# A change to a kernel

A Trainium2 kernel in raw Bass. Each change is traced through the code before it is run; then its result is given, and at the end why.

## The inputs

From the reference program:

~~~python
kernel_name = 'mk_seq_postln_d2_jaxref_r8_c25c16'
~~~

The reference program's inputs, by name, type and shape:

~~~text
L0_attn_x: float32 [8, 256, 128]
L0_attn_Wqkv: float32 [128, 384]
L0_attn_bqkv: float32 [384]
L0_attn_Wproj: float32 [128, 128]
L0_attn_bproj: float32 [128]
L0_ffn_W_exp: float32 [128, 512]
L0_ffn_b_exp: float32 [512]
L0_ffn_up_weights: float32 [9, 256, 2, 2]
L0_ffn_up_bias: float32 [512]
L0_ffn_down_weights: float32 [9, 256, 2, 2]
L0_ffn_W_con: float32 [512, 128]
L0_ffn_b_con: float32 [128]
L0_ffn_down_bias: float32 [128]
L1_attn_Wqa: float32 [128, 64]
L1_attn_Wqb: float32 [64, 128]
L1_attn_Wkva: float32 [128, 32]
L1_attn_Wkvb: float32 [32, 64]
L1_attn_Wout: float32 [128, 128]
L1_attn_bout: float32 [128]
L1_ffn_w_gate: int32 [384, 128]
L1_ffn_w_up: int32 [384, 128]
L1_ffn_w_down: int32 [128, 384]
~~~

## The kernel

This version passes the check below. Parts that the changes do not touch are left out, as marked.

~~~python
import numpy as np
import concourse.bass as bass
from concourse import mybir
from contextlib import ExitStack
NB = 8
T = 256
W = 128
P = 128
H = 16
D = W // H
TOK = NB * T
NT = TOK // P
QT = T // P
HU = 512
HC = HU // P
LOW = 7
HS = 384
SC = HS // P
DEQUANT = float(np.float32(1.0 / 127.0))
QLORA, KVLORA, KVH = 64, 32, 4
FT = 512
NF = TOK // FT
FS = FT // P
EPS = 1e-5
SCALE = float(D) ** -0.5
MASKED = -1e30
BATCHES = 2 * NB
HEADS = BATCHES * H
# ... lines 29 to 65 stand in the diff
    return n if rest == 0 and 0 <= n < NF else None
def block_kernel(nc, x_nat, x_t, ones, wqk0, wv0, bqk0, bv0, wproj, bproj, u0, d0, fac_u, fac_d, bfw, bup, bcon, bdown,
# ... lines 68 to 73 left out
    with ctx:
        def sb(name, shape, dt=F32):
            return ctx.enter_context(nc.sbuf_tensor(name, shape, dt))
        def sem(name):
            return ctx.enter_context(nc.semaphore(name))
# ... lines 79 to 88 left out
        down = sb("down", [P, HC, W])
# ... lines 90 to 95 left out
        bhid = sb("bhid", [P, HC])
        bcon_sb = sb("bcon_sb", [P, W])
        bdown_sb = sb("bdown_sb", [P, W])
        wup = sb("wup", [P, HU])
# ... lines 100 to 114 left out
        xt = sb("xt", [P, TOK])
        xb = sb("xb", [P, NT, W])
        qk = sb("qk", [P, 2, 2, T])
        ry = sb("ry", [P, 2, T])
        rs = sb("rs", [P, 2, T])
        QK = sb("QK", [P, QK_RING, GROUPS, 2, T])
        V = sb("V", [P, V_RING, 4, VPAD])
# ... lines 122 to 124 left out
        E = sb("E", [P, E_RING, 4, 2 * T])
        O = sb("O", [P, 2, 2, T])
        rec = sb("rec", [P, 4 * QT * 2, 2])
        at = sb("at", [P, QT, W])
        att = sb("att", [P, T])
        NA, N0, N1 = [{"r": sb(f"r_{k}", [P, n, W]), "stats": sb(f"stats_{k}", [P, n, 6]), "mv": sb(f"mv_{k}", [P, n, 2]),
                       "ve": sb(f"ve_{k}", [P, n]), "nm": sb(f"nm_{k}", [P, n]), "rstd": sb(f"rstd_{k}", [P, n]),
                       "ln": sb(f"ln_{k}", [P, 2, n, W])}
                      for k, n in (("a", QT), ("f", FS), ("g", QT))]
        hid0 = sb("hid0", [P, HC, FT])
        hid1 = sb("hid1", [P, 2, SC, T])
        th = sb("th", [P, 2, T])
        gated = sb("gated", [P, 2, T])
        SM = [ctx.enter_context(nc.psum_tensor(f"SM{i}", [P, 512], F32)) for i in range(S_RING)]
        ST = [ctx.enter_context(nc.psum_tensor(f"ST{i}", [P, 512], F32)) for i in range(S_RING)]
        G = [ctx.enter_context(nc.psum_tensor(f"G{i}", [P, 512], F32)) for i in range(2)]
# ... lines 141 to 147 stand in the diff
        up_ready, wup_ps, wup_ready, bhid_ready = sem("up_ready"), sem("wup_ps"), sem("wup_ready"), sem("bhid_ready")
        wl1_ps, wl1_ready, wf_ready = sem("wl1_ps"), sem("wl1_ready"), sem("wf_ready")
        pool_chain, dve_chain, act_chain = sem("pool_chain"), sem("dve_chain"), sem("act_chain")
        A = {n: sem(f"a_{n}") for n in (
            "qk_ps", "qk_out", "y_out", "rotated", "v_ps", "v_ready", "sm_ps", "max_done", "mt_ps", "mt_ready",
# ... lines 153 to 159 stand in the diff
        ones_in = [sem(f"ones_in{i}") for i in range(QK_RING)]
        m_in = [sem(f"m_in{i}") for i in range(4)]
        swapped = [sem(f"swapped{i}") for i in range(2)]
        stored = [sem(f"stored{i}") for i in range(2)]
        g_bank = {}
# ... lines 165 to 167 left out
        def layer(b):
            return b // NB
# ... lines 170 to 173 left out
        def _(sp):
# ... lines 175 to 178 left out
            late = [(ld["bv"], wproj_sb[:, :], wproj), (ld["bv"], bproj_sb[:, :], over_partitions(bproj)),
# ... lines 180 to 183 left out
            late += [(ld["next"], dst[:, :], over_partitions(src))
                     for dst, src in ((bcon_sb, bcon), (bdown_sb, bdown), (bout_sb, bout))]
            late += [(ld["next"], wout_sb[:, :], wout)]
            late += [(ld["l1"], dst[:, :], src)
# ... lines 188 to 224 stand in the diff
        def _(pe):
            claims = []
            def claim(task, semaphore, value):
                if len(claims) >= 2:
                    pe.wait_ge(*claims[-2])
                bank = G[len(claims) % 2]
                claims.append((semaphore, value))
                g_bank[task] = bank
# ... lines 233 to 239 stand in the diff
                        pe.wait_ge(A["max_done"], m - S_RING + 1)
                rows = slice(STRIP * j, STRIP * j + MAXROW)
                q = QK[rows, b % QK_RING, r, 0, c * P:(c + 1) * P]
                if layer(b) == 0:
                    cols, keys = slice(c * T, (c + 1) * T), slice(0, T)
# ... lines 245 to 251 stand in the diff
                if c == 0:
                    if m % 8 == 0:
                        n = m // 8
                        pe.wait_ge(m_in[n % 4], 16 * (n // 4 + 1))
                    if m % H == 0 and b < QK_RING:
# ... lines 257 to 306 stand in the diff
                        pe.wait_ge(ld["id"], 16)
                    pe.wait_ge(A["max_done"], 8 * (n + 1))
                    for q in range(QT):
                        ins = nc.tensor.transpose(bank[0:8, q * P:(q + 1) * P], mx[:, n % 2, q, :], id32[:, :])
                    ins.then_inc(A["mt_ps"], 1)
                if (b := batch_at(g, AT_T)) is not None:
                    bank = claim(("t", b), A["at_ready"], b + 1)
                    pe.wait_ge(A["o_ready"], 2 * (b + 1))
# ... lines 315 to 340 left out
                        ins = nc.tensor.transpose(bank[:, q * P:(q + 1) * P], NA["ln"][:, b % 2, q, :], id32[:, :])
                    ins.then_inc(A["xt_ps"], 1)
                if (b := batch_at(g, AT_QK)) is not None:
# ... lines 344 to 351 left out
                    else:
                        bank = claim(("qk", b), A["y_out"], b - NB + 1)
                        if b % 2 == 0:
                            pe.wait_ge(F0["xt_ready"], (b - NB) // 2 + 1)
                        if b == NB:
                            pe.wait_ge(wl1_ready, 1)
                    w = wqk_sb if layer(b) == 0 else wl1
# ... lines 359 to 365 stand in the diff
                    x0 = (b % NB) * T
                    for k in range(QT):
# ... lines 368 to 386 stand in the diff
                    for s in range(FS):
# ... lines 388 to 409 stand in the diff
                    bank = claim("bv", bproj_ready, 1)
                    pe.wait_ge(bv_ready, 1)
                    pe.wait_ge(ld["bv"], 32)
                    nc.tensor.matmul(bank[:, 0:W], bv_all[:, :], wproj_sb[:, :], start=True, stop=True).then_inc(bv_ps, 1)
                if g == JOIN:
                    bank = claim("join", wl1_ready, 1)
# ... lines 416 to 441 left out
        def _(act):
            act.dma_start(wqk_sb[:, :, :], wqk0).then_inc(ld["qk"], 16)
            act.dma_start(bqk_sb[:, :], bqk0).then_inc(ld["qk"], 16)
# ... lines 445 to 476 stand in the diff
                        act.wait_ge(m_in[(n - 2) % 4], 16 * ((n - 2) // 4 + 1))
                    act.activation(mt[:, n % 2, :], g_bank["mt", n][0:8, 0:T], ACT.Copy).then_inc(A["mt_ready"], 1)
                if (b := batch_at(g, AT_ATT)) is not None:
# ... lines 480 to 482 left out
                    act.activation(att[:, :], g_bank["att", b][:, 0:T], ACT.Copy).then_inc(A["att_ready"], 1)
# ... lines 484 to 487 left out
                if (b := batch_at(g, AT_QK)) is not None:
                    act.wait_ge(A["qk_ps"], b + 1)
                    if layer(b) == 0:
                        if b >= 2:
                            act.wait_ge(qk_in[(b - 2) % QK_RING], 16 * STRIPS * ((b - 2) // QK_RING + 1))
                        else:
                            act.wait_ge(ld["qk"], 32)
                        for s in range(2):
                            act.activation(qk[:, b % 2, s, :], g_bank["qk", b][:, s * T:(s + 1) * T], ACT.Identity,
                                           bias=bqk_sb[:, s:s + 1]).then_inc(A["qk_out"], 1)
                    else:
                        if b > NB:
# ... lines 500 to 506 stand in the diff
                    elif b == 0:
                        act.wait_ge(v_clean, 3)
# ... lines 509 to 524 stand in the diff
                        .then_inc(wl1_ready, 1)
                for i in range(2):
                    if g == BXU[i]:
                        act.wait_ge(bx_ps, i + 1)
                        act.activation(up[0][:, 2 * i:2 * i + 2, :],
                                       g_bank["bxu", i][:, 0:2 * (W + 1)].rearrange("p (c w) -> p c w", c=2), ACT.Copy).then_inc(bx_out, 1)
# ... lines 531 to 533 left out
                if g == TURN:
                    act.wait_ge(wup_ps, 1)
                    act.activation(wup[:, :], g_bank["turn"][:, :], ACT.Copy).then_inc(wup_ready, 1)
        @block.vector
        def _(dve):
            links = [0]
            def link(ins):
# ... lines 541 to 551 stand in the diff
            dve.wait_ge(v_clean, 1)
            for e in range(2):
                for x in range(2):
                    ones = V[:, :, 2 * x + e, :][:, :, 16 - 7 * e:16 - 7 * e + 8 * VCOL - 15]
                    ins = nc.vector.memset(ones[:, :, 0:8 * VCOL - 15:VCOL], 1.0)
                ins.then_inc(v_clean, 1)
# ... lines 558 to 565 stand in the diff
                    dve.wait_ge(A["sm_ps"], m + 1)
                    if m % 8 == 0 and n >= 2:
                        dve.wait_ge(A["mt_ps"], n - 1)
                    bank = SM[m % S_RING]
                    if layer(b) == 0:
                        ins = nc.vector.tensor_reduce(mx[:, n % 2, :, i], bank[:, :].rearrange("p (q k) -> p q k", q=QT),
                                                      AX.X, ALU.max, negate=True)
                    else:
                        if m == NB * H:
                            dve.wait_ge(ld["rope"], 48)
                        if m >= NB * H + 2:
                            dve.wait_ge(A["max_done"], m - 1)
                        for q, lo, hi in ((1, 0, T), (0, T, T + P)):
                            ins = nc.vector.tensor_tensor_reduce(
# ... lines 580 to 585 stand in the diff
                    link(nc.vector.reciprocal(rec[:, :, :], found[:, :, 2 * D:2 * D + 2]))
                    if b:
                        dve.wait_ge(A["att_ps"], b)
                    nc.vector.tensor_tensor(at[:, :, :].rearrange("p q (x e d) -> p (q x) e d", e=2, d=D),
                                            found[:, :, 0:2 * D].rearrange("p x (e d) -> p x e d", d=D),
                                            rec[:, :, :].unsqueeze(3).broadcast_to([P, 16, 2, D]), ALU.mult).then_inc(A["at_ready"], 1)
                if (b := batch_at(g, AT_PROJ)) is not None:
# ... lines 593 to 595 left out
                    if layer(b) == 1 and b % 2 == 0:
                        dve.wait_ge(F0["xb_ready"], (b - NB) // 2 + 1)
                    if b:
                        dve.wait_ge(A["ln_ready"], b)
                    x0 = QT * (b % NB)
# ... lines 601 to 638 stand in the diff
        @block.gpsimd
        def _(pool):
            links = [0]
            def link(ins):
                links[0] += 1
                ins.then_inc(pool_chain, 1)
                pool.wait_ge(pool_chain, links[0])
            def normalise(N, n, parity, ln_ready):
                nc.gpsimd.tensor_scalar(N["nm"][:, :], N["mv"][:, :, 0], -1.0, 0.0, ALU.mult, ALU.add)
                link(nc.gpsimd.tensor_scalar(N["ve"][:, :], N["mv"][:, :, 1], 1.0, EPS, ALU.mult, ALU.add))
                link(nc.gpsimd.tensor_tensor(N["rstd"][:, :], N["ve"][:, :], half[:, 0:n], ALU.pow))
                for s in range(n):
                    ins = nc.gpsimd.tensor_scalar(N["ln"][:, parity, s, :], N["r"][:, s, :], N["nm"][:, s:s + 1],
                                                  N["rstd"][:, s:s + 1], ALU.add, ALU.mult)
                ins.then_inc(ln_ready, 1)
            def paths(i):
                for s in range(1, LOW):
# ... lines 656 to 658 left out
                    src = (facs if s == 1 else path)[i][:, :, old]
                    pattern = "p c (b l) -> p c b l" if i == 0 else "p c (l b) -> p c l b"
                    wide = src.unsqueeze(2 + i).broadcast_to([P, HC, 2, n] if i == 0 else [P, HC, n, 2])
                    ins = nc.gpsimd.tensor_tensor(path[i][:, :, new].rearrange(pattern, b=2), wide,
# ... lines 663 to 666 left out
            def mix(src, dst, c, stage, n, done):
# ... lines 668 to 671 left out
                pairs = (slice(0, HC, 2), slice(1, HC, 2)) if stage == 0 else (slice(0, 2), slice(2, HC))
                for here, there in (pairs, pairs[::-1]):
                    ins = nc.gpsimd.tensor_tensor(other[:, here, 0:n], src[:, there], weight(1, here), ALU.mult)
                link(ins)
                ins = nc.gpsimd.tensor_tensor(dst, own[:, :, 0:n], other[:, :, 0:n], ALU.add)
                ins.then_inc(done, 1)
# ... lines 678 to 697 stand in the diff
                if (b := batch_at(g, AT_LN)) is not None:
                    if b == 0:
                        pool.wait_ge(half_ready, 1)
                    pool.wait_ge(A["var_ready"], b + 1)
                    if b >= 2:
                        pool.wait_ge(A["xt_ps"], b - 1)
                    normalise(NA, QT, b % 2, A["ln_ready"])
                    pool.wait_ge(A["ln_ready"], b + 1)
                    dst, src = xb[:, QT * (b % NB):QT * (b % NB + 1), :], NA["ln"][:, b % 2, :, :]
                    if layer(b) == 0:
                        if b == 0:
                            pool.wait_ge(bnext_ready, 1)
                        nc.gpsimd.tensor_tensor(dst, src, bcon_sb[:, :].unsqueeze(1).broadcast_to([P, QT, W]), ALU.add)\
                            .then_inc(A["xb_ready"], 1)
# ... lines 712 to 729 stand in the diff
                if g == XB_AT:
                    pool.wait_ge(ld["xb"], 16)
                    pool.wait_ge(bproj_ready, 1)
                    nc.gpsimd.tensor_tensor(xb[:, :, :], xb[:, :, :], bproj_sb[:, :].unsqueeze(1).broadcast_to([P, NT, W]), ALU.add)\
# ... lines 734 to 746 stand in the diff
                    pool.wait_ge(up_ready, 1)
                    mix(up[1][:, :, :], up[0][:, :, :], 0, 1, W + 1, up_ready)
                    pool.wait_ge(up_ready, 2)
                    nc.gpsimd.tensor_tensor(bhid[:, :], up[0][:, :, W], bup_sb[:, :], ALU.add).then_inc(bhid_ready, 1)
                if g == WF_AT:
# ... lines 752 to 799 left out
    (vh, vd), rows = _value_order()
# ... lines 801 to 842 left out
~~~

## The check

Each version is built for the chip and then run in the instruction-level simulator with its race detector on. The run must end, and the outputs must be finite and agree with the reference within bounds. A version can fail by a data race, a semaphore race, a deadlock, NaN or inf, wrong values, a read of memory that it has not written, or a refusal by the build. The simulator fills memory that was never written with NaN and refuses most reads of bytes that still belong to an earlier tile.

## Change 1, to the kernel above

~~~diff
--- before.py
+++ after.py
@@ -29,37 +29,25 @@
 QUADS = HEADS // 4
 STRIPS, GROUPS, STRIP = 4, 4, 32
 ROWS, MAXROW = D, STRIP - 1
-QK_RING, V_RING, E_RING, S_RING = 4, 3, 5, 3
+QK_RING, V_RING, E_RING, S_RING = 4, 3, 4, 3
 VCOL, VPAD = 32, 264
 FAC = 2 ** (LOW + 1) - 2
 LEAD = 18
-AT_QK, AT_QKIN, AT_ROPE = (-27, -35), (-26, -28), (None, -31)
-AT_MT, AT_V = (-7, 1), 3
-AT_PV = ((10, 18), (12, 20))
-AT_T, AT_ATT, AT_PROJ, AT_LN, AT_XT = (20, 22), (22, 24), (24, 26), (27, 28), (30, 31)
-AT_UP1, AT_DN1, AT_OUT1 = (34, 37, 39), 43, 46
-LAST_UP1, LAST_DN1, LAST_OUT1 = (32, 33, 34), 35, 36
-AT_UP0, AT_DN0, AT_LN0, AT_XT0 = (48, 49), 55, 58, 63
-MASK_LAG = 5
-BXU, BXD, TURN, JOIN, BV, XB_AT, WF_AT = (4, 5), 12, 20, -2, -4, 8, 30
-FIRST, FINAL = AT_QK[0], HEADS + 32
-SLOTS = range(FIRST, FINAL)
-def batch_at(g, offsets):
-    for b in range(BATCHES):
-        at = offsets[b // NB]
-        if at is not None and g == H * b + at:
-            return b
-    return None
+AT_QK, AT_QKIN, AT_ROPE = -36, (-34, -28), -32
+AT_MT, AT_V, AT_PV = (-10, -2), -6, (10, 18)
+AT_T, AT_ATT, AT_PROJ, AT_LN, AT_XT = 20, 22, 24, 26, 30
+AT_UP1, AT_DN1, AT_OUT1 = (32, 34, 36), 40, 44
+AT_UP0, AT_GELU, AT_DN0, AT_LN0, AT_XT0 = (48, 50, 52, 56), 58, (64, 68), 70, 76
+BXU, BXD, TURN, JOIN, BV, XB_AT, WF_AT, LATE = (4, 6), 12, 28, -2, -4, 8, 30, -30
+FIRST, FINAL = AT_QK, HEADS + 32
+STEPS = range(FIRST, FINAL, 2)
+def batch_at(g, offset, layers=(0, 1)):
+    b, rest = divmod(g - offset, H)
+    return b if rest == 0 and 0 <= b < BATCHES and b // NB in layers else None
 def half_at(g, offsets):
-    for b in range(BATCHES):
-        for t in range(2):
-            if g == H * b + offsets[t]:
-                return 2 * b + t
-    return None
-def ffn1_at(g, offset, last):
-    for b in range(NB):
-        if g == H * (NB + b) + (last if b == NB - 1 else offset):
-            return b
+    for t in range(2):
+        if (b := batch_at(g, offsets[t])) is not None:
+            return 2 * b + t
     return None
 def tile_at(g, offset):
     n, rest = divmod(g - offset, 2 * H)
@@ -141,7 +129,7 @@
         ld = {n: sem(f"ld_{n}") for n in ("x0", "x", "qk", "v", "id", "bf", "up", "bv", "bvc", "xb", "proj", "l1", "next", "rope", "gate")}
         zeros_ready, v_clean, half_ready = sem("zeros_ready"), sem("v_clean"), sem("half_ready")
         bv_ready, bproj_ready, xb0_ready, bnext_ready = sem("bv_ready"), sem("bproj_ready"), sem("xb0_ready"), sem("bnext_ready")
-        bv_ps = sem("bv_ps")
+        bv_ps, filled = sem("bv_ps"), sem("filled")
         path_ready = [sem(f"path_ready{i}") for i in range(2)]
         mid_ready = sem("mid_ready")
         bx_ps, bx_out, bd_ps, bd_out = sem("bx_ps"), sem("bx_out"), sem("bd_ps"), sem("bd_out")
@@ -153,7 +141,7 @@
             "st_ps", "exp_done", "masked", "pv_ps", "o_ready", "t_ps", "at_ready", "att_ps", "att_ready", "proj_ps",
             "res_done", "var_ready", "ln_ready", "xt_ps", "xt_ready", "xb_ready")}
         F0 = {n: sem(f"f0_{n}") for n in (
-            "up_ps", "hid_ready", "down_ps", "res_done", "var_ready", "ln_ready", "xt_ps", "xt_ready", "xb_ready")}
+            "up_ps", "pre_ready", "hid_ready", "down_ps", "res_done", "var_ready", "ln_ready", "xt_ps", "xt_ready", "xb_ready")}
         F1 = {n: sem(f"f1_{n}") for n in (
             "up_ps", "th_ready", "hid_ready", "down_ps", "res_done", "var_ready", "ln_ready")}
         qk_in = [sem(f"qk_in{i}") for i in range(QK_RING)]
@@ -188,37 +176,40 @@
                      for dst, src in ((wqa_sb, wqa_t), (wqb_sb, wqb), (wkva_sb, wkva_t), (wkvb_sb, wkvb))]
             late += [(ld["rope"], ropec_sb[:, :, :], rope_c), (ld["rope"], ropes_sb[:, :, :], rope_s),
                      (ld["rope"], mask_sb[:, :], causal), (ld["gate"], wi[:, :, :], wi_all)]
-            for g in SLOTS:
-                if (b := batch_at(g, AT_QKIN)) is not None:
-                    if b < NB:
-                        sp.wait_ge(A["qk_out"], 2 * (b + 1))
-                    else:
-                        sp.wait_ge(A["rotated"], b - NB + 1)
-                    if b < QK_RING:
-                        sp.wait_ge(zeros_ready, b + 1)
-                        sp.dma_start(QK[MAXROW:P:STRIP, b, :, 1, :], ones).then_inc(ones_in[b], 16)
-                    else:
-                        sp.wait_ge(A["st_ps"], H * (b - QK_RING + 1))
-                    for j in range(STRIPS):
-                        sp.dma_start(QK[STRIP * j:STRIP * j + ROWS, b % QK_RING, :, :, :], qk[j:P:STRIPS, b % 2, :, :])\
-                            .then_inc(qk_in[b % QK_RING], 16)
-                if (b := batch_at(g - 1, (None, AT_QK[1]))) is not None:
+            for g in STEPS:
+                for l in range(2):
+                    if (b := batch_at(g, AT_QKIN[l], (l,))) is not None:
+                        if l == 0:
+                            sp.wait_ge(A["qk_out"], 2 * (b + 1))
+                        else:
+                            sp.wait_ge(A["rotated"], b - NB + 1)
+                        if b < QK_RING:
+                            sp.wait_ge(zeros_ready, b + 1)
+                        else:
+                            sp.wait_ge(A["st_ps"], H * (b - QK_RING + 1))
+                        for j in range(STRIPS):
+                            sp.dma_start(QK[STRIP * j:STRIP * j + ROWS, b % QK_RING, :, :, :], qk[j:P:STRIPS, b % 2, :, :])\
+                                .then_inc(qk_in[b % QK_RING], 16)
+                        if b < QK_RING:
+                            sp.dma_start(QK[MAXROW:P:STRIP, b, :, 1, :], ones).then_inc(ones_in[b], 16)
+                if (b := batch_at(g - 2, AT_QK, (1,))) is not None:
                     sp.wait_ge(A["y_out"], b - NB + 1)
                     if b > NB:
                         sp.wait_ge(A["rotated"], b - NB)
                     for lo in (0, P // 2):
                         hi = P // 2 - lo
                         sp.dma_start(rs[lo:lo + P // 2, :, :], ry[hi:hi + P // 2, :, :]).then_inc(swapped[b % 2], 16)
-                if (n := half_at(g - 1, AT_MT)) is not None:
+                if (n := half_at(g - 2, AT_MT)) is not None:
                     b, t = divmod(n, 2)
                     sp.wait_ge(A["mt_ready"], n + 1)
                     sp.dma_start(QK[MAXROW:P:STRIP, b % QK_RING, 2 * t:2 * t + 2, 0, :], mt[:, n % 2, :]).then_inc(m_in[n % 4], 16)
-                if 0 <= g - FIRST - 3 < len(late):
-                    loaded, dst, src = late[g - FIRST - 3]
+                if 0 <= (i := (g - LATE) // 2) < len(late):
+                    loaded, dst, src = late[i]
                     sp.dma_start(dst, src).then_inc(loaded, 16)
-                if (b := ffn1_at(g, AT_OUT1, LAST_OUT1)) is not None:
-                    sp.wait_ge(F1["ln_ready"], b + 1)
-                    sp.dma_start(out[:, b * QT:(b + 1) * QT, :], N1["ln"][:, b % 2, :, :]).then_inc(stored[b % 2], 16)
+                if (b := batch_at(g, AT_OUT1, (1,))) is not None:
+                    i = b - NB
+                    sp.wait_ge(F1["ln_ready"], i + 1)
+                    sp.dma_start(out[:, i * QT:(i + 1) * QT, :], N1["ln"][:, i % 2, :, :]).then_inc(stored[i % 2], 16)
             for i in range(2):
                 sp.wait_ge(stored[i], 16 * NB // 2)
         @block.tensor
@@ -233,7 +224,7 @@
                 return bank
             def max_scores(m, c):
                 b, r, j = place(m)
-                if c == 0:
+                if c == 1:
                     if m % H == 0:
                         pe.wait_ge(qk_in[b % QK_RING], 16 * STRIPS * (b // QK_RING + 1))
                     if m >= S_RING:
@@ -245,7 +236,7 @@
                 else:
                     cols, keys = (slice(T, T + P), slice(0, P)) if c == 0 else (slice(0, T), slice(0, T))
                 ins = nc.tensor.matmul(SM[m % S_RING][:, cols], q, QK[rows, b % QK_RING, r, 1, keys], start=True, stop=True)
-                if c == 1:
+                if c == 0:
                     ins.then_inc(A["sm_ps"], 1)
             def exp_scores(m, c):
                 b, r, j = place(m)
@@ -257,50 +248,35 @@
                         pe.wait_ge(ones_in[b], 16)
                     if m >= S_RING:
                         pe.wait_ge(A["exp_done"], m - S_RING + 1)
+                    else:
+                        pe.wait_ge(filled, m + LEAD - S_RING + 1)
                 rows = slice(STRIP * j, STRIP * (j + 1))
                 q0 = c * P if layer(b) == 1 else 0
                 ins = nc.tensor.matmul(ST[m % S_RING][:, c * T:(c + 1) * T - q0], QK[rows, b % QK_RING, r, 1, c * P:(c + 1) * P],
                                        QK[rows, b % QK_RING, r, 0, q0:T], start=True, stop=True)
                 if c == 1:
                     ins.then_inc(A["st_ps"], 1)
-            def hidden0(n, c):
-                bank = claim(("up0", n, c), F0["hid_ready"], HC * n + c + 1)
-                if c == 0:
-                    pe.wait_ge(A["xt_ready"], 2 * (n + 1))
-                    if n == 0:
-                        pe.wait_ge(wup_ready, 1)
-                nc.tensor.matmul(bank[:, :], wup[:, c * P:(c + 1) * P], xt[:, n * FT:(n + 1) * FT],
-                                 start=True, stop=True).then_inc(F0["up_ps"], 1)
-            for g in SLOTS:
-                for c in range(2):
-                    if 0 <= g + LEAD - c < HEADS:
-                        max_scores(g + LEAD - c, c)
-                for c in range(2):
-                    if 0 <= g - c < HEADS:
-                        exp_scores(g - c, c)
-                if (n := tile_at(g, AT_UP0[1])) is not None:
-                    hidden0(n, 2)
-                    hidden0(n, 3)
-                for t in range(2):
-                    if (b := batch_at(g, tuple(o[t] for o in AT_PV))) is not None:
-                        n = 2 * b + t
-                        bank = claim(("pv", n), A["o_ready"], n + 1)
-                        if layer(b) == 0:
-                            pe.wait_ge(A["exp_done"], 8 * (n + 1))
-                        else:
-                            pe.wait_ge(A["masked"], 4 * (n - 2 * NB + 1))
-                        if t == 0:
-                            pe.wait_ge(A["v_ready"], b + 1)
-                        for e in range(2):
-                            for k in range(QT):
-                                q0 = k * P if layer(b) == 1 else 0
-                                for j in range(STRIPS):
-                                    col = VPAD * 2 * k + 256 * e + VCOL * (STRIPS * t + j)
-                                    values = V[:, b % V_RING, :, :].rearrange("p x c -> p (x c)")[:, col:col + VCOL]
-                                    ins = nc.tensor.matmul(bank[VCOL * j:VCOL * (j + 1), q0:T], values,
-                                                           E[:, (2 * n + e) % E_RING, j, k * T:(k + 1) * T - q0],
-                                                           start=(e == 0 and k == 0), stop=(e == 1 and k == QT - 1))
-                        ins.then_inc(A["pv_ps"], 1)
+            def filler(m, c):
+                j = m % STRIPS
+                rows = slice(STRIP * j, STRIP * j + MAXROW)
+                if c == 0 and m >= S_RING - LEAD:
+                    pe.wait_ge(filled, m + LEAD - S_RING + 1)
+                ins = nc.tensor.matmul(ST[m % S_RING][:, c * T:(c + 1) * T], QK[rows, 0, 0, 1, c * P:(c + 1) * P],
+                                       QK[rows, 0, 0, 0, :], start=True, stop=True)
+                if c == 1:
+                    ins.then_inc(filled, 1)
+            def scores(g):
+                for long in range(2):
+                    for m in (g + LEAD, g + LEAD + 1):
+                        if 0 <= m < HEADS:
+                            max_scores(m, 1 - long)
+                    for m in (g, g + 1):
+                        if 0 <= m < HEADS:
+                            exp_scores(m, long)
+                        elif -LEAD <= m < 0:
+                            filler(m, long)
+            for g in STEPS:
+                scores(g)
                 if (n := half_at(g, AT_MT)) is not None:
                     bank = claim(("mt", n), A["mt_ready"], n + 1)
                     if n == 0:
@@ -359,7 +335,12 @@
                     for s in range(2):
                         ins = nc.tensor.matmul(bank[:, s * T:(s + 1) * T], w[:, s, :], x, start=True, stop=True)
                     ins.then_inc(A["qk_ps"], 1)
-                if (b := batch_at(g, (AT_V, AT_V))) is not None:
+                if g == FIRST:
+                    pe.wait_ge(zeros_ready, QK_RING)
+                    for i in range(3):
+                        nc.tensor.matmul(ST[i][:, :], QK[:, QK_RING - 1, 0, 0, 0:P],
+                                         QK[:, QK_RING - 1, 0, :, :].rearrange("p s t -> p (s t)"), start=True, stop=True)
+                if (b := batch_at(g, AT_V)) is not None:
                     bank = claim(("v", b), A["v_ready"], b + 1)
                     if b == 0:
                         pe.wait_ge(ld["v"], 16)
@@ -368,19 +349,47 @@
                         ins = nc.tensor.matmul(bank[:, k * P:(k + 1) * P], xt[:, x0 + k * P:x0 + (k + 1) * P],
                                                wv_sb[:, :] if layer(b) == 0 else wl1[:, 2, :], start=True, stop=True)
                     ins.then_inc(A["v_ps"], 1)
-                if (n := tile_at(g, AT_UP0[0])) is not None:
-                    hidden0(n, 0)
-                    hidden0(n, 1)
-                if (n := tile_at(g, AT_DN0)) is not None:
-                    bank = claim(("dn0", n), F0["res_done"], n + 1)
-                    pe.wait_ge(F0["hid_ready"], HC * (n + 1))
-                    if n == 0:
-                        pe.wait_ge(bd_out, 1)
-                    for s in range(FS):
-                        for c in range(HC):
-                            ins = nc.tensor.matmul(bank[:, s * W:(s + 1) * W], hid0[:, c, s * P:(s + 1) * P], down[:, c, :],
-                                                   start=(c == 0), stop=(c == HC - 1))
-                    ins.then_inc(F0["down_ps"], 1)
+                if (n := half_at(g, AT_PV)) is not None:
+                    b, t = divmod(n, 2)
+                    bank = claim(("pv", n), A["o_ready"], n + 1)
+                    if layer(b) == 0:
+                        pe.wait_ge(A["exp_done"], 8 * (n + 1))
+                    else:
+                        pe.wait_ge(A["masked"], 4 * (n - 2 * NB + 1))
+                    if t == 0:
+                        pe.wait_ge(A["v_ready"], b + 1)
+                    for e in range(2):
+                        for k in range(QT):
+                            q0 = k * P if layer(b) == 1 else 0
+                            for j in range(STRIPS):
+                                col = VPAD * 2 * k + 256 * e + VCOL * (STRIPS * t + j)
+                                values = V[:, b % V_RING, :, :].rearrange("p x c -> p (x c)")[:, col:col + VCOL]
+                                ins = nc.tensor.matmul(bank[VCOL * j:VCOL * (j + 1), q0:T], values,
+                                                       E[:, (2 * n + e) % E_RING, j, k * T:(k + 1) * T - q0],
+                                                       start=(e == 0 and k == 0), stop=(e == 1 and k == QT - 1))
+                    ins.then_inc(A["pv_ps"], 1)
+                for c in range(HC):
+                    if (n := tile_at(g, AT_UP0[c])) is not None:
+                        bank = claim(("up0", n, c), F0["pre_ready"], HC * n + c + 1)
+                        if c == 0:
+                            pe.wait_ge(A["xt_ready"], 2 * (n + 1))
+                            if n == 0:
+                                pe.wait_ge(wup_ready, 1)
+                        nc.tensor.matmul(bank[:, :], wup[:, c * P:(c + 1) * P], xt[:, n * FT:(n + 1) * FT],
+                                         start=True, stop=True).then_inc(F0["up_ps"], 1)
+                for half_tile in range(2):
+                    if (n := tile_at(g, AT_DN0[half_tile])) is not None:
+                        bank = claim(("dn0", n, half_tile), F0["res_done"], 2 * n + half_tile + 1)
+                        if half_tile == 0:
+                            pe.wait_ge(F0["hid_ready"], n + 1)
+                            if n == 0:
+                                pe.wait_ge(bd_out, 1)
+                        for i in range(2):
+                            for c in range(HC):
+                                s = 2 * half_tile + i
+                                ins = nc.tensor.matmul(bank[:, i * W:(i + 1) * W], hid0[:, c, s * P:(s + 1) * P], down[:, c, :],
+                                                       start=(c == 0), stop=(c == HC - 1))
+                        ins.then_inc(F0["down_ps"], 1)
                 if (n := tile_at(g, AT_XT0)) is not None:
                     bank = claim(("xt0", n), F0["xt_ready"], n + 1)
                     pe.wait_ge(F0["ln_ready"], n + 1)
@@ -388,22 +397,24 @@
                         ins = nc.tensor.transpose(bank[:, s * P:(s + 1) * P], N0["ln"][:, n % 2, s, :], id32[:, :])
                     ins.then_inc(F0["xt_ps"], 1)
                 for c in range(SC):
-                    if (b := ffn1_at(g, AT_UP1[c], LAST_UP1[c])) is not None:
-                        bank = claim(("up1", b, c), F1["hid_ready"], SC * b + c + 1)
+                    if (b := batch_at(g, AT_UP1[c], (1,))) is not None:
+                        i = b - NB
+                        bank = claim(("up1", i, c), F1["hid_ready"], SC * i + c + 1)
                         if c == 0:
-                            pe.wait_ge(A["xt_ready"], NB + b + 1)
-                            if b == 0:
+                            pe.wait_ge(A["xt_ready"], b + 1)
+                            if i == 0:
                                 pe.wait_ge(wf_ready, 2)
                         for s in range(2):
                             ins = nc.tensor.matmul(bank[:, s * T:(s + 1) * T], wf[:, s, c * P:(c + 1) * P],
-                                                   xt[:, b * T:(b + 1) * T], start=True, stop=True)
+                                                   xt[:, i * T:(i + 1) * T], start=True, stop=True)
                         ins.then_inc(F1["up_ps"], 1)
-                if (b := ffn1_at(g, AT_DN1, LAST_DN1)) is not None:
-                    bank = claim(("dn1", b), F1["res_done"], b + 1)
-                    pe.wait_ge(F1["hid_ready"], SC * (b + 1))
+                if (b := batch_at(g, AT_DN1, (1,))) is not None:
+                    i = b - NB
+                    bank = claim(("dn1", i), F1["res_done"], i + 1)
+                    pe.wait_ge(F1["hid_ready"], SC * (i + 1))
                     for q in range(QT):
                         for c in range(SC):
-                            ins = nc.tensor.matmul(bank[:, q * W:(q + 1) * W], hid1[:, b % 2, c, q * P:(q + 1) * P],
+                            ins = nc.tensor.matmul(bank[:, q * W:(q + 1) * W], hid1[:, i % 2, c, q * P:(q + 1) * P],
                                                    wf[:, 2, c * W:(c + 1) * W], start=(c == 0), stop=(c == SC - 1))
                     ins.then_inc(F1["down_ps"], 1)
                 if g == BV:
@@ -445,32 +456,17 @@
             act.dma_start(bv_sb[:, :], bv0).then_inc(ld["bvc"], 16)
             act.wait_ge(half_ready, 1)
             act.activation(warm[:, :], half[:, 0:1], ACT.Exp).then_inc(act_chain, 1)
-            for g in SLOTS:
-                if 0 <= (m := g - 1) < HEADS:
-                    a, j = divmod(m, 4)
-                    b = m // H
-                    act.wait_ge(A["st_ps"], m + 1)
-                    if a >= E_RING:
-                        act.wait_ge(A["pv_ps"], (a - E_RING) // 2 + 1)
-                    n = 2 * T if layer(b) == 0 else T + P
-                    act.activation(E[:, a % E_RING, j, 0:n], ST[m % S_RING][:, 0:n], ACT.Exp, scale=SCALE)\
-                        .then_inc(A["exp_done"], 1)
-                if (n := tile_at(g, AT_UP0[1])) is not None:
-                    if n == 0:
-                        act.wait_ge(bhid_ready, 1)
-                    if n:
-                        act.wait_ge(F0["down_ps"], n)
-                    for c in range(HC):
-                        act.wait_ge(F0["up_ps"], HC * n + c + 1)
-                        act.activation(hid0[:, c, :], g_bank["up0", n, c][:, :], ACT.Gelu, bias=bhid[:, c:c + 1])\
-                            .then_inc(F0["hid_ready"], 1)
-                for t in range(2):
-                    if (b := batch_at(g, tuple(o[t] for o in AT_PV))) is not None:
-                        n = 2 * b + t
-                        act.wait_ge(A["pv_ps"], n + 1)
-                        if b >= 2:
-                            act.wait_ge(A["t_ps"], b - 1)
-                        act.activation(O[:, b % 2, t, :], g_bank["pv", n][:, 0:T], ACT.Copy).then_inc(A["o_ready"], 1)
+            for g in STEPS:
+                for m in (g, g + 1):
+                    if 0 <= m < HEADS:
+                        a, j = divmod(m, 4)
+                        b = m // H
+                        act.wait_ge(A["st_ps"], m + 1)
+                        if a >= E_RING:
+                            act.wait_ge(A["pv_ps"], (a - E_RING) // 2 + 1)
+                        n = 2 * T if layer(b) == 0 else T + P
+                        act.activation(E[:, a % E_RING, j, 0:n], ST[m % S_RING][:, 0:n], ACT.Exp, scale=SCALE)\
+                            .then_inc(A["exp_done"], 1)
                 if (n := half_at(g, AT_MT)) is not None:
                     act.wait_ge(A["mt_ps"], n + 1)
                     if n >= 2:
@@ -500,7 +496,7 @@
                             act.wait_ge(A["rotated"], b - NB)
                         act.activation(ry[:, :, :], g_bank["qk", b][:, :].rearrange("p (s t) -> p s t", s=2), ACT.Copy)\
                             .then_inc(A["y_out"], 1)
-                if (b := batch_at(g, (AT_V, AT_V))) is not None:
+                if (b := batch_at(g, AT_V)) is not None:
                     act.wait_ge(A["v_ps"], b + 1)
                     if b >= V_RING:
                         act.wait_ge(A["pv_ps"], 2 * (b - V_RING + 1))
@@ -509,16 +505,26 @@
                     values = V[:, b % V_RING, :, 0:256].rearrange("p x (s c) -> p x s c", c=VCOL)[:, :, :, 0:D]
                     act.activation(values, g_bank["v", b][:, 0:T].rearrange("p (x s d) -> p x s d", x=4, d=D), ACT.Copy)\
                         .then_inc(A["v_ready"], 1)
+                if (n := half_at(g, AT_PV)) is not None:
+                    b, t = divmod(n, 2)
+                    act.wait_ge(A["pv_ps"], n + 1)
+                    if b >= 2:
+                        act.wait_ge(A["t_ps"], b - 1)
+                    act.activation(O[:, b % 2, t, :], g_bank["pv", n][:, 0:T], ACT.Copy).then_inc(A["o_ready"], 1)
                 if (n := tile_at(g, AT_XT0)) is not None:
                     act.wait_ge(F0["xt_ps"], n + 1)
                     act.activation(xt[:, n * FT:(n + 1) * FT], g_bank["xt0", n][:, :], ACT.Copy).then_inc(F0["xt_ready"], 1)
                 for c in range(SC):
-                    if (b := ffn1_at(g, AT_UP1[c], LAST_UP1[c])) is not None:
-                        i = SC * b + c
+                    if (b := batch_at(g, AT_UP1[c], (1,))) is not None:
+                        i = SC * (b - NB) + c
                         act.wait_ge(F1["up_ps"], i + 1)
                         if i >= 2:
                             act.wait_ge(F1["hid_ready"], i - 1)
-                        act.activation(th[:, i % 2, :], g_bank["up1", b, c][:, 0:T], ACT.Tanh, scale=0.5).then_inc(F1["th_ready"], 1)
+                        act.activation(th[:, i % 2, :], g_bank["up1", b - NB, c][:, 0:T], ACT.Tanh, scale=0.5)\
+                            .then_inc(F1["th_ready"], 1)
+                if (n := tile_at(g, AT_GELU)) is not None:
+                    act.wait_ge(F0["pre_ready"], HC * (n + 1))
+                    act.activation(hid0[:, :, :], hid0[:, :, :], ACT.Gelu).then_inc(F0["hid_ready"], 1)
                 if g == JOIN:
                     act.wait_ge(wl1_ps, 1)
                     act.activation(wl1[:, :, :], g_bank["join"][:, 0:3 * W].rearrange("p (s w) -> p s w", s=3), ACT.Copy)\
@@ -541,11 +547,11 @@
                 links[0] += 1
                 ins.then_inc(dve_chain, 1)
                 dve.wait_ge(dve_chain, links[0])
-            def statistics(N, n, var_ready):
-                for s in range(n):
+            def statistics(N, first, n, var_ready):
+                for s in range(first, first + n):
                     ins = nc.vector.bn_stats(N["stats"][:, s, :], N["r"][:, s, :])
                 link(ins)
-                for s in range(n):
+                for s in range(first, first + n):
                     ins = nc.vector.bn_aggr(N["mv"][:, s, :], N["stats"][:, s, :])
                 ins.then_inc(var_ready, 1)
             nc.vector.memset(V[:, :, :, :], 0.0).then_inc(v_clean, 1)
@@ -558,8 +564,10 @@
             dve.wait_ge(ld["id"], 16)
             dve.wait_ge(ld["bvc"], 16)
             nc.vector.tensor_scalar(bv_all[:, :], id32[:, :], 0.0, bv_sb[:, 0:1], ALU.mult, ALU.add).then_inc(bv_ready, 1)
-            for g in SLOTS:
-                if 0 <= (m := g + LEAD - 1) < HEADS:
+            for g in STEPS:
+                for m in (g + LEAD, g + LEAD + 1):
+                    if not 0 <= m < HEADS:
+                        continue
                     b, r, j = place(m)
                     n = m // 8
                     i = 2 * j + r % 2
@@ -580,6 +588,19 @@
                                 out=masked_s[:, m % 2, lo:hi], in0=bank[:, lo:hi], in1=mask_sb[:, T + lo - hi:T], scale=-1.0,
                                 scalar=3.0e38, op0=ALU.add, op1=ALU.min, accum_out=mx[:, n % 2, q, i:i + 1])
                     ins.then_inc(A["max_done"], 1)
+                for c in range(SC):
+                    if (b := batch_at(g - 2, AT_UP1[c], (1,))) is not None:
+                        i = SC * (b - NB) + c
+                        bank = g_bank["up1", b - NB, c]
+                        dve.wait_ge(F1["th_ready"], i + 1)
+                        if c == 0 and b >= NB + 2:
+                            dve.wait_ge(F1["down_ps"], b - NB - 1)
+                        if i >= 2:
+                            dve.wait_ge(F1["hid_ready"], i - 1)
+                        link(nc.vector.scalar_tensor_tensor(out=gated[:, i % 2, :], in0=th[:, i % 2, :], scalar=1.0,
+                                                            in1=bank[:, 0:T], op0=ALU.add, op1=ALU.mult))
+                        nc.vector.tensor_tensor(hid1[:, b % 2, c, :], bank[:, T:2 * T], gated[:, i % 2, :], ALU.mult)\
+                            .then_inc(F1["hid_ready"], 1)
                 if (b := batch_at(g, AT_T)) is not None:
                     dve.wait_ge(A["t_ps"], b + 1)
                     found = g_bank["t", b][:, :].rearrange("p (x c) -> p x c", c=VCOL)
@@ -601,38 +622,38 @@
                     nc.vector.tensor_tensor(NA["r"][:, :, :], g_bank["proj", b][:, 0:T].rearrange("p (q w) -> p q w", q=QT),
                                             xb[:, x0:x0 + QT, :], ALU.add).then_inc(A["res_done"], 1)
                     dve.wait_ge(A["res_done"], b + 1)
-                    statistics(NA, QT, A["var_ready"])
-                if (n := tile_at(g, AT_DN0)) is not None:
-                    dve.wait_ge(F0["down_ps"], n + 1)
-                    dve.wait_ge(A["xb_ready"], 2 * (n + 1))
-                    if n:
-                        dve.wait_ge(F0["ln_ready"], n)
-                    nc.vector.tensor_tensor(N0["r"][:, :, :], g_bank["dn0", n][:, :].rearrange("p (s w) -> p s w", s=FS),
-                                            xb[:, FS * n:FS * (n + 1), :], ALU.add).then_inc(F0["res_done"], 1)
-                    dve.wait_ge(F0["res_done"], n + 1)
-                    statistics(N0, FS, F0["var_ready"])
-                for c in range(SC):
-                    if (b := ffn1_at(g, AT_UP1[c], LAST_UP1[c])) is not None:
-                        i = SC * b + c
-                        bank = g_bank["up1", b, c]
-                        dve.wait_ge(F1["th_ready"], i + 1)
-                        if c == 0 and b >= 2:
-                            dve.wait_ge(F1["down_ps"], b - 1)
-                        if i >= 2:
-                            dve.wait_ge(F1["hid_ready"], i - 1)
-                        link(nc.vector.scalar_tensor_tensor(out=gated[:, i % 2, :], in0=th[:, i % 2, :], scalar=1.0,
-                                                            in1=bank[:, 0:T], op0=ALU.add, op1=ALU.mult))
-                        nc.vector.tensor_tensor(hid1[:, b % 2, c, :], bank[:, T:2 * T], gated[:, i % 2, :], ALU.mult)\
-                            .then_inc(F1["hid_ready"], 1)
-                if (b := ffn1_at(g, AT_DN1, LAST_DN1)) is not None:
-                    dve.wait_ge(F1["down_ps"], b + 1)
-                    dve.wait_ge(A["xb_ready"], NB + b + 1)
-                    if b:
-                        dve.wait_ge(F1["ln_ready"], b)
-                    nc.vector.tensor_tensor(N1["r"][:, :, :], g_bank["dn1", b][:, 0:T].rearrange("p (q w) -> p q w", q=QT),
-                                            xb[:, QT * b:QT * (b + 1), :], ALU.add).then_inc(F1["res_done"], 1)
-                    dve.wait_ge(F1["res_done"], b + 1)
-                    statistics(N1, QT, F1["var_ready"])
+                    statistics(NA, 0, QT, A["var_ready"])
+                for c in range(HC):
+                    if (n := tile_at(g, AT_UP0[c])) is not None:
+                        if n == 0 and c == 0:
+                            dve.wait_ge(bhid_ready, 1)
+                        if n and c == 0:
+                            dve.wait_ge(F0["down_ps"], 2 * n)
+                        dve.wait_ge(F0["up_ps"], HC * n + c + 1)
+                        nc.vector.tensor_scalar(hid0[:, c, :], g_bank["up0", n, c][:, :], bhid[:, c:c + 1], None, ALU.add)\
+                            .then_inc(F0["pre_ready"], 1)
+                for half_tile in range(2):
+                    if (n := tile_at(g, AT_DN0[half_tile])) is not None:
+                        i = 2 * n + half_tile
+                        dve.wait_ge(F0["down_ps"], i + 1)
+                        dve.wait_ge(A["xb_ready"], 2 * (n + 1))
+                        if n:
+                            dve.wait_ge(F0["ln_ready"], n)
+                        part = slice(2 * half_tile, 2 * half_tile + 2)
+                        nc.vector.tensor_tensor(N0["r"][:, part, :], g_bank["dn0", n, half_tile][:, 0:T].rearrange("p (s w) -> p s w", s=2),
+                                                xb[:, 2 * i:2 * i + 2, :], ALU.add).then_inc(F0["res_done"], 1)
+                        dve.wait_ge(F0["res_done"], i + 1)
+                        statistics(N0, 2 * half_tile, 2, F0["var_ready"])
+                if (b := batch_at(g, AT_DN1, (1,))) is not None:
+                    i = b - NB
+                    dve.wait_ge(F1["down_ps"], i + 1)
+                    dve.wait_ge(A["xb_ready"], b + 1)
+                    if i:
+                        dve.wait_ge(F1["ln_ready"], i)
+                    nc.vector.tensor_tensor(N1["r"][:, :, :], g_bank["dn1", i][:, 0:T].rearrange("p (q w) -> p q w", q=QT),
+                                            xb[:, QT * i:QT * (i + 1), :], ALU.add).then_inc(F1["res_done"], 1)
+                    dve.wait_ge(F1["res_done"], i + 1)
+                    statistics(N1, 0, QT, F1["var_ready"])
                 if g == BV:
                     dve.wait_ge(bv_ps, 1)
                     nc.vector.tensor_tensor(bproj_sb[:, :], g_bank["bv"][:, 0:W], bproj_sb[:, :], ALU.add).then_inc(bproj_ready, 1)
@@ -678,20 +699,20 @@
             nc.gpsimd.memset(half[:, :], -0.5).then_inc(half_ready, 1)
             for i in range(QK_RING):
                 nc.gpsimd.memset(QK[:, i, :, :, :], 0.0).then_inc(zeros_ready, 1)
-            for g in SLOTS:
-                if g >= NB * H and (a := (g - MASK_LAG) // 4) >= NB * 4 and (g - MASK_LAG) % 4 == 0 and a < QUADS:
+            for g in STEPS:
+                if NB * H <= g - 4 < HEADS and g % 4 == 0:
+                    a = g // 4 - 1
                     pool.wait_ge(A["exp_done"], 4 * (a + 1))
                     for c in (0, T):
                         e = E[:, a % E_RING, :, c:c + P]
                         nc.gpsimd.affine_select(out=e, in_=e, pattern=[[0, 4], [1, P]], compare_op=ALU.is_ge,
                                                 fill=0.0, base=0, channel_multiplier=-1).then_inc(A["masked"], 1)
-                if (b := batch_at(g, AT_ROPE)) is not None:
+                if (b := batch_at(g, AT_ROPE, (1,))) is not None:
                     if b == NB:
                         pool.wait_ge(ld["rope"], 48)
                     i = b - NB
                     pool.wait_ge(swapped[b % 2], 32 * (i // 2 + 1))
-                    if b >= 2:
-                        pool.wait_ge(qk_in[(b - 2) % QK_RING], 16 * STRIPS * ((b - 2) // QK_RING + 1))
+                    pool.wait_ge(qk_in[(b - 2) % QK_RING], 16 * STRIPS * ((b - 2) // QK_RING + 1))
                     nc.gpsimd.tensor_tensor(ry[:, :, :], ry[:, :, :], ropec_sb[:, :, :], ALU.mult)
                     link(nc.gpsimd.tensor_tensor(rs[:, :, :], rs[:, :, :], ropes_sb[:, :, :], ALU.mult))
                     nc.gpsimd.tensor_tensor(qk[:, b % 2, :, :], ry[:, :, :], rs[:, :, :], ALU.add).then_inc(A["rotated"], 1)
@@ -712,18 +733,19 @@
                     else:
                         nc.gpsimd.tensor_scalar(dst, src, 1.0, 0.0, ALU.mult, ALU.add).then_inc(A["xb_ready"], 1)
                 if (n := tile_at(g, AT_LN0)) is not None:
-                    pool.wait_ge(F0["var_ready"], n + 1)
+                    pool.wait_ge(F0["var_ready"], 2 * (n + 1))
                     if n >= 2:
                         pool.wait_ge(F0["xt_ps"], n - 1)
                     normalise(N0, FS, n % 2, F0["ln_ready"])
                     pool.wait_ge(F0["ln_ready"], n + 1)
                     nc.gpsimd.tensor_tensor(xb[:, FS * n:FS * (n + 1), :], N0["ln"][:, n % 2, :, :],
                                             bout_sb[:, :].unsqueeze(1).broadcast_to([P, FS, W]), ALU.add).then_inc(F0["xb_ready"], 1)
-                if (b := ffn1_at(g, AT_DN1 + 1, LAST_DN1 + 1)) is not None:
-                    pool.wait_ge(F1["var_ready"], b + 1)
-                    if b >= 2:
-                        pool.wait_ge(stored[b % 2], 16 * (b // 2))
-                    normalise(N1, QT, b % 2, F1["ln_ready"])
+                if (b := batch_at(g - 2, AT_DN1, (1,))) is not None:
+                    i = b - NB
+                    pool.wait_ge(F1["var_ready"], i + 1)
+                    if i >= 2:
+                        pool.wait_ge(stored[i % 2], 16 * (i // 2))
+                    normalise(N1, QT, i % 2, F1["ln_ready"])
                 if g == BXU[0] - 2:
                     pool.wait_ge(ld["up"], 32)
                     paths(0)
@@ -734,13 +756,13 @@
                         .then_inc(xb0_ready, 1)
                     pool.wait_ge(ld["next"], 64)
                     nc.gpsimd.tensor_tensor(bcon_sb[:, :], bcon_sb[:, :], bdown_sb[:, :], ALU.add).then_inc(bnext_ready, 1)
-                if g == BXD - 3:
+                if g == BXD - 4:
                     pool.wait_ge(ld["bf"], 64)
                     paths(1)
                     mix(d_sb[:, :, :], up[1][:, :, 0:W], 1, 1, W, mid_ready)
                     pool.wait_ge(mid_ready, 1)
                     mix(up[1][:, :, 0:W], d_sb[:, :, :], 1, 0, W, mid_ready)
-                if g == BXD + 1:
+                if g == BXD + 2:
                     pool.wait_ge(mid_ready, 2)
                     pool.wait_ge(bx_out, 2)
                     mix(up[0][:, :, :], up[1][:, :, :], 0, 0, W + 1, up_ready)
~~~

### Trace

1. Hunks in order.
   - Constants: `E_RING` 5→4, new offsets, `STEPS` of stride 2, `batch_at` by divmod with a layer filter, `ffn1_at` gone.
   - Semaphores: `filled` and `F0["pre_ready"]` are new.
   - SP: the ones DMA moves after the strip DMAs, and late loads run one per step from -30.
   - PE scores: column order reversed in `max_scores`, with `filler` writing ST before step 0. `hidden0` is inlined.
   - PE: zero matmuls at `FIRST`, PV moved, and dn0 split into halves (keys `("dn0", n, half)`).
   - ACT: two exps per step, one in-place Gelu over `hid0`.
   - DVE: bias add into `hid0`, up1 gating one step later, partial statistics.
   - Pool: mask, rope, LN0 and `BXD` offsets.

2. Offsets. All are even, so stride 2 meets each. First trips: QK b=0 at -36 and b=1 at -20. Last trips for b=15: XT at 270, UP1 at 272/274/276, DVE gating up to 278, DN1 at 280, pool at 282, OUT1 at 284, all below 288. No work is lost.

3. Is the SM ring still safe with c=1 first? `if c == 1` holds the waits and comes first; `if c == 0` increments and comes last. For m the wait is `max_done >= m-2`, which releases score m-3. For the second score of a step, m+1, it needs score m-2, handled in the previous step. In layer 1 the two writes cover columns 0..255 and 256..383, and DVE reads those ranges only. Closed.

4. ST ring and fillers. Filler index i=m+18 waits `filled >= i-2` for i≥3, so filler i-3 on the same bank is complete. Real m=0,1,2 wait for 16,17,18; ST[0] was last written by m=-3 (i=15), count 16. The filler reads QK slot 0 rows 0..30; at g=-18 `max_scores(0,1)` has already waited `qk_in[0] >= 64`. Row 31, written by the ones and mt DMAs, is outside the slice. Slot 0 is refilled only after `st_ps >= 16`. No overlap.

5. Zero matmuls at `FIRST`. They read slot 3 after `zeros_ready >= 4`, so all four memsets have landed. The strip and ones DMAs into slot 3 for b=3 follow `qk_out >= 8`, hence PE's fourth `qk_ps`, issued after these reads. Can a zero matmul and the first filler of one ST bank collide as different row tiles? The zero matmul covers all 128 rows and the filler lies inside them. The Trainium skill's PSUM page warns of different row tiles of one tiling mode; the TensorE page states that matmuls start and complete in program order. The full-height operand occupies every row group, and QK for b=1 is issued in between. No semaphore stands there, so a small doubt remains about the detector.

6. E ring of 4. Quad a waits `pv_ps >= (a-4)//2+1`. PV n is at step 8n+10 and needs `exp_done` 8n+8, supplied by step 8n+6. Quad 2n+4 begins at step 8n+16, after it. In layer 1 the mask for quad a runs at step 4a+4: a=32 at 132, a=63 at 256. PV n needs both its quads masked, the later at step 8n+8. PV waits for the mask, so the reuse wait also covers the pool's accesses. No cycle, no race.

7. mt. The half with index n=2b is at 16b-10; scores 16b..16b+7 are complete by step 16b-12. SP sends at 16b-8 and exp needs it at 16b. The second half is at -2, sent at 0, needed at 8. Closed.

8. QK input. The layer 0 DMA at 16b-34 needs `st_ps >= 16(b-3)`, supplied near 16b-50. Layer 1: y at -36, swap at -34, rope at -32, DMA at -28, first score at -18. The removed `if b >= 2` was always true for b≥8. Layer 1's QK at 92, 124, 156, 188 needs XT0 tiles from 76, 108, 140, 172. All earlier.

9. Late loads. JOIN at -2 appears to need the l1 loads; its PE lines are left out, as is part of the list. SP can first stick behind JOIN at step 8, where `mt_ready >= 3` is waited, so entries up to index 18 (step 6) are issued regardless. The visible groups before l1 hold six entries, plus the hidden lines 180 to 183. Those leave no printed evidence of passing 18.

10. V at 16b-6. The ring wait `pv_ps >= 2(b-2)` is met by step 16b-30. The xt reads follow QK of the same b, by which PE had done the loading or ready wait. ACT order at a shared step is V then PV, as on PE.

11. FFN0. The bias add waits `up_ps` and, at c=0, `down_ps >= 2n`; the previous tile's last down is at 36+32n, before 48+32n. Gelu at 58+32n waits `pre_ready` 4(n+1), so it reads only completed writes, and its in-place pattern is identical. Down waits `hid_ready >= n+1`. The halves write r and stats slices 0..1 and 2..3; pool waits `var_ready >= 2(n+1)`. Rewriting r waits `ln_ready >= n`. The [P,1] bias with a PSUM input is legal on DVE.

12. Does a late up1 release stop claim? up1 claimed at s is released by DVE at s+2, after the maxima for scores(s+2), which PE issues before its claims. Crowded case: step 160 claims dn0(3,0), up1 c0; 162 claims pv, up1 c1; 164 claims t, dn0(3,1), up1 c2. pv waits dn0(3,0), up1 c1 waits up1 c0 (DVE 162), t waits pv, dn0(3,1) waits up1 c1 (DVE 164, before its t), up1 c2 waits t. At 166 mt waits dn0(3,1), att waits up1 c2 (DVE 166). Each is reachable. `hid1` uses b%2 on DVE and i%2 on PE, equal since NB=8.

13. Setup steps: BXU 4 and 6, pool 8 then 14, TURN 28 before up0 at 48; `bhid_ready` is waited by DVE, its reader now. The order of producers is kept. SBUF shrinks, and PSUM stays 3+3+2=8 banks.

14. No fault follows from the printed lines. The riskiest new access is the zero and filler writing of ST, closed by PE's ordered matmuls and the `filled` waits; the hidden late-list length is second. The forecast is a pass.

Verdict before the run: it passes the check (chance of passing: 81 in 100).

### Result

The version passed the check. It also gave the right result on a Trainium2 chip.

## Why change 1 passed

A near version failed with a data race:

~~~text
PsumBankConflict: PSUM bank conflict (core 0): PE WRITE(ST0) and the earlier PE WRITE(ST0) both use PSUM bank 3, partitions 0-31, and nothing orders them: the earlier instruction is PE instruction #14 and engine PE is only synchronized with PE instructions through #12. PSUM collision: two Tensor Engine matmuls from different row tiles (stationary operands at SBUF partitions 64 and 32, tiling mode 32x128) write the same PSUM bank quadrant (partitions 0-127 and 0-127) without ordering. The PE array runs different row tiles of one tiling mode concurrently; on trn2 this is NRT error 1004 (PSUM_COLLISION) at 4 or more fp32 columns per matmul and silently wrong sums at 1-2 columns.
[cut]
~~~

From that version to this one:

~~~diff
--- before.py
+++ after.py
@@ -130,5 +130,5 @@
         zeros_ready, v_clean, half_ready = sem("zeros_ready"), sem("v_clean"), sem("half_ready")
         bv_ready, bproj_ready, xb0_ready, bnext_ready = sem("bv_ready"), sem("bproj_ready"), sem("xb0_ready"), sem("bnext_ready")
-        bv_ps = sem("bv_ps")
+        bv_ps, filled = sem("bv_ps"), sem("filled")
         path_ready = [sem(f"path_ready{i}") for i in range(2)]
         mid_ready = sem("mid_ready")
@@ -249,4 +249,6 @@
                     if m >= S_RING:
                         pe.wait_ge(A["exp_done"], m - S_RING + 1)
+                    else:
+                        pe.wait_ge(filled, m + LEAD - S_RING + 1)
                 rows = slice(STRIP * j, STRIP * (j + 1))
                 q0 = c * P if layer(b) == 1 else 0
@@ -258,6 +260,10 @@
                 j = m % STRIPS
                 rows = slice(STRIP * j, STRIP * j + MAXROW)
-                nc.tensor.matmul(ST[m % S_RING][:, c * T:(c + 1) * T], QK[rows, 0, 0, 1, c * P:(c + 1) * P], QK[rows, 0, 0, 0, :],
-                                 start=True, stop=True)
+                if c == 0 and m >= S_RING - LEAD:
+                    pe.wait_ge(filled, m + LEAD - S_RING + 1)
+                ins = nc.tensor.matmul(ST[m % S_RING][:, c * T:(c + 1) * T], QK[rows, 0, 0, 1, c * P:(c + 1) * P],
+                                       QK[rows, 0, 0, 0, :], start=True, stop=True)
+                if c == 1:
+                    ins.then_inc(filled, 1)
             def scores(g):
                 for long in range(2):
~~~

The easiest place to break is the new `filler` writes before score 0. Filler `m` starts at partition `STRIP * (m % STRIPS)` and writes bank `m % S_RING`, so m=-18 starts at partition 64 and m=-15 at 32, both on ST0. Those are the partitions and the bank in the near version's message, so its pair is likely these two.

That version had no `filled` semaphore. Here `if c == 1` raises it on the last half of each filler. The next user of the bank waits `filled >= m + LEAD - S_RING + 1`: 1 for m=-15, which means m=-18 has completed. The first real scores have no earlier exp to wait for. Their `else` branch waits 16, 17 and 18, which covers fillers -3, -2 and -1. For m=0 at partition 0, the last writer of ST0 is m=-3 at partition 32.

The deciding rule is in the message and in the Trainium skill's PSUM page, which agree: matmuls from different row tiles of one tiling mode must not write one bank quadrant unordered, and on trn2 this raises error 1004, or silently gives wrong sums at 1-2 columns. Program order on PE does not meet it. These matmuls write 256 columns, or 128 for a layer 1 half. The near version was not run on a chip as far as is printed.

The trace in hindsight. The forecast was right. Step 4 decided it: it followed `filled >= i-2` to filler i-3 on the same bank and found 16, 17, 18 for the first real scores, which recount correctly. It did not work out that successive users of a bank start at different partitions, the reason the wait is needed. The result settles step 5's doubt about the checker and the full-height zero matmuls, on this schedule, and the chip's result was right too. Steps 9 and 14 left the length of the late list open because lines are left out; the completed run settles it.

To carry over. When matmuls are added on a rotating PSUM bank, compute bank and start partition for each pair of successive users, including the hand-over to the real work. Where the row tiles differ within one tiling mode and the writes share a bank quadrant, find a wait on the earlier matmul's completion or an explicit drain, since queue order on PE is not enough.
